# A change to a kernel

A Trainium2 kernel in raw Bass. Each change is traced through the code before it is run; then its result is given, and at the end why.

## The inputs

The reference program's inputs, by name, type and shape:

~~~text
x: float32 [16, 112, 256]
ctx_1024: float32 [16, 375, 256]
L0_attn_Wq: float32 [256, 256]
L0_attn_bq: float32 [256]
L0_attn_Wk: float32 [256, 256]
L0_attn_bk: float32 [256]
L0_attn_Wv: float32 [256, 256]
L0_attn_bv: float32 [256]
L0_attn_Wo: float32 [256, 256]
L0_attn_bo: float32 [256]
L0_attn_relpos_table: float32 [128, 256]
L0_attn_ln_gamma: float32 [256]
L0_attn_ln_beta: float32 [256]
L0_attn_Wrk: float32 [256, 256]
L0_attn_brk: float32 [256]
L0_attn_Wrq: float32 [256, 256]
L0_attn_brq: float32 [256]
L0_xattn_Wq: float32 [256, 256]
L0_xattn_Wk: float32 [256, 256]
L0_xattn_Wv: float32 [256, 256]
L0_xattn_gru_wih: float32 [768, 256]
L0_xattn_gru_whh: float32 [768, 256]
L0_xattn_gru_bih: float32 [768]
L0_xattn_gru_bhh: float32 [768]
L0_xattn_slot_norm_w: float32 [256]
L0_xattn_input_norm_w: float32 [256]
L0_ffn_w_gate: float32 [704, 256]
L0_ffn_w_up: float32 [704, 256]
L0_ffn_w_down: float32 [256, 704]
~~~

## The kernel

This version passes the check below. Parts that the changes do not touch are left out, as marked.

~~~python
from contextlib import ExitStack
import concourse.bass as bass
from concourse import mybir
F32 = mybir.dt.float32
I32 = mybir.dt.int32
ALU = mybir.AluOpType
ACT = mybir.ActivationFunctionType
AX = mybir.AxisListType
P = 128
B, S, D = 16, 112, 256
NH, HD, WIN = 16, 16, 128
M_CTX = 375
I_FF = 704
T = B * S
KT = D // P
HH = NH // 2
BH = B * HH
LN_EPS = 1e-5
NEG = -1.0e30
def decoder_kernel(nc, a, out, debug=None):
    with ExitStack() as ctx:
        ident = ctx.enter_context(nc.sbuf_tensor("ident", [P, P], F32))
        x_tok = ctx.enter_context(nc.sbuf_tensor("x_tok", [S, B, D], F32))
        project_and_attend(nc, a, ident, x_tok)
        if debug == "attn":
            return dump(nc, out, x_tok)
# ... lines 27 to 29 left out
        with ExitStack() as inner:
            w = SlotWeights(nc, inner)
            join_and_fold(nc, a, ident, x_tok, x_T, w)
            if debug == "join":
                return dump(nc, out, x_tok)
            rounds(nc, a, ident, x_T, w, w_gu, w_dn)
        feed_forward(nc, ident, x_tok, x_T, w_gu, w_dn, out)
def after(eng, sem, count):
    if not (isinstance(count, int) and count <= 0):
        eng.wait_ge(sem, count)
def wait_apart(eng, settled, sem, count):
    if isinstance(count, int):
        after(eng, sem, count)
    else:
        count = eng.to_reg(count)
        eng.wait_ge(*settled)
        eng.wait_ge(sem, count)
def steps(eng, n, body, head=1, tail=0):
    for i in range(head):
        body(i)
    with eng.Fori(head, n - tail) as i:
        body(i)
    for i in range(n - tail, n):
        body(i)
def by_pairs(eng, step):
    for b in range(6):
        step(b, b % 2)
    with eng.Fori(3, B // 2 - 2) as n:
        step(2 * n, 0)
        step(2 * n + 1, 1)
    for b in range(B - 4, B):
        step(b, b % 2)
def exists(b):
    return not isinstance(b, int) or 0 <= b < B
# ... lines 64 to 82 left out
def quantise(eng, q, src, done, count, i, before=None):
    if i:
        eng.wait_ge(before or done, count)
    if i == 0:
        ins = eng.tensor_reduce(q.amax[:, :], blocks(src), AX.X, ALU.max, apply_absolute_value=True)
    elif i == 1:
        ins = eng.tensor_scalar(q.scale[:, :], q.amax[:, :], 1.0 / 6.0, 1e-12, ALU.mult, ALU.max)
    elif i == 2:
        ins = eng.reciprocal(q.inv[:, :], q.scale[:, :])
    elif i == 3:
        ins = eng.scalar_tensor_tensor(out=blocks(q.y[:, :]), in0=blocks(src), scalar=SHRINK, in1=over(q.inv, q.parts, q.nb),
                                       op0=ALU.mult, op1=ALU.mult)
    elif i == 4:
        ins = eng.tensor_scalar(q.m[:, :].bitcast(I32), q.y[:, :].bitcast(I32), EXPONENT, None, ALU.bitwise_and)
    elif i == 5:
        ins = eng.tensor_scalar(q.m[:, :], q.m[:, :], 1.0, MAGIC, ALU.max, ALU.mult)
# ... lines 99 to 103 left out
def row(v, parts):
    return v.rearrange("(o n) -> o n", o=1).broadcast_to([parts, v.shape[0]])
def dump(nc, out, t):
    with nc.semaphore("dump_sem") as s, nc.Block() as block:
        @block.sync
        def _(sp):
            sp.dma_start(out.rearrange("b s d -> s b d"), t[:, :, :]).then_inc(s, 16)
            sp.wait_ge(s, 16)
def project_and_attend(nc, a, ident, o_tok):
    with ExitStack() as ctx:
        def sb(name, shape, dt=F32):
            return ctx.enter_context(nc.sbuf_tensor(name, shape, dt))
        def sem(name):
            return ctx.enter_context(nc.semaphore(name))
        q_scr = nc.dram_tensor("q_scratch", [4, P, T], F32, kind="Internal").ap()
        qk_T = sb("qk_T", [P, 4, T])
        v_tok = sb("v_tok", [S, B, NH, HD + 1])
        rel_T = sb("rel_T", [P, 4, 240])
        head_mask = sb("head_mask", [P, HH])
        project(nc, a, ident, qk_T, v_tok, rel_T, head_mask, q_scr)
        attend(nc, ident, qk_T, v_tok, rel_T, head_mask, q_scr, o_tok)
def project(nc, a, ident, qk_T, v_tok, rel_T, head_mask, q_scr):
    PAIR = 2 * S
    NP = B // 2
    with ExitStack() as ctx:
        def sb(name, shape, dt=F32):
            return ctx.enter_context(nc.sbuf_tensor(name, shape, dt))
        def ps(name, shape):
            return ctx.enter_context(nc.psum_tensor(name, shape, F32))
        def sem(name):
            return ctx.enter_context(nc.semaphore(name))
# ... lines 135 to 172 left out
        def _(sp):
            def load(i, slot):
                sp.dma_start(x_in[:, slot], a["x"][bass.ds(2 * i, 2)].rearrange("b s d -> s b d")).then_inc(s_x[slot], 16)
            def store(i):
                sp.wait_ge(s_qke, i + 1)
                sp.dma_start(q_scr[:, :, bass.ds(i * PAIR, PAIR)].rearrange("k p t -> p k t"),
# ... lines 179 to 181 left out
            def two(n):
                for u in range(2):
                    sp.wait_ge(s_tr, 2 * n + u + 1)
                    load(2 * n + u + 2, u)
                    store(2 * n + u)
            steps(sp, NP // 2 - 1, two)
            store(NP - 2)
            store(NP - 1)
            sp.wait_ge(s_scr, 16 * NP)
        @block.gpsimd
        def _(pool):
            pool.memset(ident[:, :], 0.0).then_inc(s_id, 1)
# ... lines 194 to 198 left out
            pool.affine_select(out=ident[:, :], in_=ident[:, :], compare_op=ALU.not_equal, fill=1.0,
# ... lines 200 to 210 left out
        def _(act):
# ... lines 212 to 217 left out
            act.dma_start(v_bias[:, :], row(a["bv"], S)).then_inc(s_w, 16)
            act.dma_start(ln_gb[:, 0], row(a["ln_gamma"], P)).then_inc(s_tab, 16)
            act.dma_start(ln_gb[:, 1], row(a["ln_beta"], P)).then_inc(s_tab, 16)
# ... lines 221 to 225 left out
            act.copy(e_T[:, :, :, :].rearrange("p t k w -> p (t k w)"), tr_ps[:, 0, :]).then_inc(s_rele, 1)
# ... lines 227 to 233 left out
            def pairs(n):
                for u in range(2):
                    i = 2 * n + u
                    act.wait_ge(s_tr, i + 1)
                    after(act, s_mm, i - 1)
                    act.copy(x_T[:, u].rearrange("p k b s -> p (k b s)"), tr_ps[:, u, 0:2 * PAIR]).then_inc(s_te, 1)
            steps(act, NP // 2, pairs)
        @block.tensor
        def _(pe):
            pe.wait_ge(s_id, 2)
            pe.wait_ge(s_rel, 9)
            for t in range(2):
                for k in range(KT):
                    at = (t * KT + k) * P
                    mm = pe.transpose(tr_ps[:, 0, at:at + P], rel_e[:, t, k * P:(k + 1) * P], ident[:, :])
# ... lines 249 to 260 left out
            def turn(i, u, count):
                pe.wait_ge(s_x[u], 16 * count)
                after(pe, s_te, i - 1)
                for b in range(2):
                    for k in range(KT):
                        at = k * PAIR + b * S
                        mm = pe.transpose(tr_ps[:, u, at:at + S], x_in[:, u, b, k * P:(k + 1) * P], ident[0:S, 0:S])
                mm.then_inc(s_tr, 1)
            def multiply(i, u):
                pe.wait_ge(s_te, i + 1)
                after(pe, s_qke, i)
# ... lines 272 to 275 left out
                after(pe, s_ve, i)
# ... lines 277 to 281 left out
            def pairs(n, last=False):
                turn(2 * n + 1, 1, n + 1)
                multiply(2 * n, 0)
                if not last:
# ... lines 286 to 288 left out
            with pe.Fori(1, NP // 2 - 1) as n:
                pairs(n)
            pairs(NP // 2 - 1, last=True)
        @block.vector
        def _(dve):
# ... lines 294 to 302 left out
            for t in range(2):
                dve.tensor_scalar(rel_tab[:, t], rel_tab[:, t], rel_mv[:, t, 0:1], rel_rs[:, t:t + 1],
                                  ALU.subtract, ALU.mult).then_inc(s_rel, 1)
            dve.wait_ge(s_rel, 7)
            dve.tensor_tensor(rel_tab[:, :, :], rel_tab[:, :, :], ln_gb[:, 0:1].broadcast_to([P, 2, D]), ALU.mult).then_inc(s_rel, 1)
# ... lines 308 to 319 left out
            steps(dve, NP, pairs)
def attend(nc, ident, qk_T, v_tok, rel_T, head_mask, q_scr, o_tok):
# ... lines 322 to 324 left out
    with ExitStack() as ctx:
        def sb(name, shape, dt=F32):
            return ctx.enter_context(nc.sbuf_tensor(name, shape, dt))
        def ps(name, shape):
            return ctx.enter_context(nc.psum_tensor(name, shape, F32))
        def sem(name):
            return ctx.enter_context(nc.semaphore(name))
# ... lines 332 to 363 left out
        NT = B
        @block.vector
        def _(dve):
            def spreads(half, base, which):
                src = qk_T[:, 2 * which:2 * which + 2].rearrange("p f (b t) -> p f b t", b=B)[:, half]
                for c in range(NC):
                    g = base + c
                    after(dve, s_rm, g - 3)
                    dve.tensor_tensor(spread[:, c % 4].rearrange("p n (b h) -> p n b h", b=B),
                                      src[:, :, c * NB:(c + 1) * NB].rearrange("p b n -> p n b").unsqueeze(3).broadcast_to([P, NB, B, HH]),
                                      head_mask[:, :].unsqueeze(1).unsqueeze(1).broadcast_to([P, NB, B, HH]),
                                      ALU.mult).then_inc(s_sp, 1)
            def add(t, b, u):
                dve.wait_ge(s_log, t + 1)
                after(dve, s_pt, t - 1)
# ... lines 379 to 385 left out
            def neg_max(t, u):
                dve.wait_ge(s_max, t + 1)
                after(dve, s_exp, t - 1)
                dve.tensor_scalar(neg_top[:, u], top[:, u], -scale, None, ALU.mult).then_inc(s_neg, 1)
            def norm(t, b, half, u):
                dve.wait_ge(s_pv, t + 1)
                after(dve, s_o, t - 1)
                dve.reciprocal(inv[:, u], o_ps[0:S, u, 0:HH * (HD + 1)].rearrange("s (h d) -> s h d", h=HH)[:, :, HD]).then_inc(s_inv, 1)
                dve.wait_ge(s_inv, t + 1)
                dve.tensor_tensor(o_tok[:, b, bass.ds(half * P, P)].rearrange("s (h d) -> s h d", h=HH),
                                  o_ps[0:S, u, 0:HH * (HD + 1)].rearrange("s (h d) -> s h d", h=HH)[:, :, 0:HD],
                                  inv[:, u].unsqueeze(2).broadcast_to([S, HH, HD]), ALU.mult).then_inc(s_o, 1)
            def half_(half):
# ... lines 399 to 409 left out
                def two(n, last=False):
                    t = t0 + 2 * n
                    logits(t + 3, 2 * n + 3, 1)
                    norm(t, 2 * n, half, 0)
                    if not last:
                        logits(t + 4, 2 * n + 4, 0)
                    norm(t + 1, 2 * n + 1, half, 1)
                steps(dve, NT // 2 - 2, two)
                two(NT // 2 - 2, last=True)
                norm(t0 + NT - 2, NT - 2, half, 0)
                norm(t0 + NT - 1, NT - 1, half, 1)
# ... lines 421 to 423 left out
        def _(act):
            def relative(base, dst, half):
                for c in range(NC):
                    g = base + c
                    act.wait_ge(s_rm, g + 1)
                    act.copy(dst[:, c * NB:(c + 1) * NB].rearrange("s n m -> s (n m)"), big[0:S, c % 4, :]).then_inc(s_re, 1)
# ... lines 430 to 434 left out
            def evac(t, u):
                act.wait_ge(s_pt, t + 1)
                after(act, s_pv, t - 1)
                act.copy(prob_T[:, u].rearrange("s (k h) j -> s k (h j)", k=2), pt_ps[0:S, :, 0:4 * S]).then_inc(s_pte, 1)
            for half in range(2):
# ... lines 440 to 447 left out
                def two(n):
                    for u in range(2):
                        evac(t0 + 2 * n + u, u)
                        expo(t0 + 2 * n + 2 + u, u)
                steps(act, NT // 2 - 1, two)
# ... lines 453 to 455 left out
        def _(pool):
            for u in range(2):
                for h in range(HH):
                    pool.tensor_copy(rhs[0:S, u, h], ident[0:S, 0:S]).then_inc(s_one, 1)
            def stage(t, b, u):
                wait_apart(pool, (s_one, 2 * HH), s_log, t - 1)
                pool.tensor_copy(lhs[0:S, u], c2p[:, :, bass.ds(b * HH, HH)].rearrange("s i h -> s h i")).then_inc(s_stage, 1)
            for half in range(2):
# ... lines 464 to 470 left out
                def two(n):
                    for u in range(2):
                        stage(t0 + 2 * n + u, 2 * n + u, u)
                steps(pool, NT // 2, two)
        @block.sync
        def _(sp):
            def rows(t, b, half, u):
                after(sp, s_log, t - 1)
                for dst, f in ((lhs, half), (rhs, 2 + half)):
                    src = q_scr[f].rearrange("(h d) (b t) -> d h b t", d=HD, b=B)[:, :, b]
                    sp.dma_start(dst[S:P, u], src).then_inc(s_rows[u], 16)
            for half in range(2):
                def two(n):
                    for u in range(2):
                        rows(half * NT + 2 * n + u, 2 * n + u, half, u)
                steps(sp, NT // 2, two)
        @block.tensor
        def _(pe):
            def relative(base, which, half):
                for c in range(NC):
                    g = base + c
                    pe.wait_ge(s_sp, g + 1)
                    after(pe, s_re, g - 3)
# ... lines 494 to 499 left out
            def logits(t, u, count):
                pe.wait_ge(s_stage, t + 1)
                pe.wait_ge(s_rows[u], 32 * count)
                after(pe, s_add, t - 1)
# ... lines 504 to 507 left out
            def turn(t, u):
                pe.wait_ge(s_exp, t + 1)
                after(pe, s_pte, t)
                for h in range(HH):
                    mm = pe.transpose(pt_ps[0:S, h // 4, (h % 4) * S:(h % 4 + 1) * S], soft[:, u, h], ident[0:S, 0:S])
                mm.then_inc(s_pt, 1)
            def values(t, b, half, u):
                pe.wait_ge(s_pte, t + 1)
                after(pe, s_o, t - 1)
# ... lines 517 to 520 left out
            for half in range(2):
# ... lines 522 to 533 left out
                def two(n, last=False):
                    turn(t0 + 2 * n + 1, 1)
                    logits(t0 + 2 * n + 3, 1, half0 + n + 2)
                    values(t0 + 2 * n, 2 * n, half, 0)
                    turn(t0 + 2 * n + 2, 0)
                    if not last:
                        logits(t0 + 2 * n + 4, 0, half0 + n + 3)
                    values(t0 + 2 * n + 1, 2 * n + 1, half, 1)
                steps(pe, NT // 2 - 2, two)
                two(NT // 2 - 2, last=True)
                turn(t0 + NT - 1, 1)
                values(t0 + NT - 2, NT - 2, half, 0)
                values(t0 + NT - 1, NT - 1, half, 1)
class SlotWeights:
    def __init__(self, nc, ctx):
        def sb(name, shape):
            return ctx.enter_context(nc.sbuf_tensor(name, shape, F32))
        self.scores = sb("w_scores", [P, KT, D])
        self.gx = sb("w_gx", [P, KT, 3 * D])
        self.gh = sb("w_gh", [P, KT, 3 * D])
        self.b_rz = sb("b_rz", [P, 4])
        self.b_hn = sb("b_hn", [P, KT])
        self.b_in = sb("b_in", [P, KT])
        self.ones = sb("ones_mat", [P, P])
def join_and_fold(nc, a, ident, x_tok, x_T, w):
    NG = 6
    with ExitStack() as ctx:
        def sb(name, shape, dt=F32):
            return ctx.enter_context(nc.sbuf_tensor(name, shape, dt))
        def ps(name, shape):
            return ctx.enter_context(nc.psum_tensor(name, shape, F32))
        def sem(name):
# ... lines 566 to 576 stand in the diff
        in_row = sb("in_row", [P, D])
        bih = sb("bih", [P, NG])
        bhh = sb("bhh", [P, NG])
        neg_half = sb("neg_half", [S, 1])
        x_in = sb("x_again", [S, 2, D])
        o_st = sb("o_staged", [S, 2, D])
        o_T = sb("o_T", [P, 2, KT, S])
        y = sb("y", [S, 2, D])
        y_n = sb("y_normed", [S, 2, D])
        st = sb("y_stats", [S, 2, 6])
        mv = sb("y_mean_var", [S, 2, 2])
        rs = sb("y_rstd", [S, 2, 1])
        f_ps = ps("f_ps", [P, 3, 512])
# ... lines 590 to 598 stand in the diff
        s_x = [sem(f"x_again_in_{i}") for i in range(2)]
        s_st = sem("o_staged_done")
        s_ot = sem("o_transposed")
        s_ote = sem("o_T_ready")
        s_y = sem("wo_multiplied")
        s_xb = sem("x_plus_bo")
        s_ya = sem("y_added")
        s_bn = sem("y_stats_done")
        s_mv = sem("y_mean_var_done")
        s_rs = sem("y_rstd_done")
        s_var = sem("y_var_eps")
        s_yn = sem("y_normed_ready")
        s_cp = sem("x_tok_written")
        s_yt = sem("y_transposed")
        s_yte = sem("x_T_written")
        block = ctx.enter_context(nc.Block())
        @block.sync
# ... lines 616 to 621 stand in the diff
            sp.dma_start(bo[:, :], row(a["bo"], S)).then_inc(s_w, 16)
            with sp.Fori(0, B // 2 - 1) as n:
                for u in range(2):
                    sp.wait_ge(s_ya, 2 * n + u + 1)
                    load(2 * n + u + 2, u)
        @block.gpsimd
        def _(pool):
# ... lines 629 to 673 stand in the diff
                act.copy(o_T[:, u].rearrange("p k s -> p (k s)"), ot_ps[:, 0:KT * S]).then_inc(s_ote, 1)
# ... lines 675 to 708 stand in the diff
                dve.wait_ge(s_ya, b + 1)
                dve.bn_stats(st[:, u], y[:, u]).then_inc(s_bn, 1)
                wait_apart(dve, (s_w, 32), s_bn, b + 1)
# ... lines 712 to 749 stand in the diff
                pe.wait_ge(s_st, b + 1)
                after(pe, s_ote, b)
                for k in range(KT):
                    mm = pe.transpose(ot_ps[:, k * S:(k + 1) * S], o_st[:, u, k * P:(k + 1) * P], ident[0:S, 0:S])
                mm.then_inc(s_ot, 1)
            def project_o(b, u):
                pe.wait_ge(s_ote, b + 1)
                after(pe, s_ya, b - 1)
                for k in range(KT):
                    mm = pe.matmul(y_ps[0:S, u, 0:D], o_T[:, u, k], wo[:, k], start=(k == 0), stop=(k == KT - 1))
                mm.then_inc(s_y, 1)
            def turn_y(b, u):
                pe.wait_ge(s_yn, b + 1)
                after(pe, s_yte, b)
                for k in range(KT):
# ... lines 765 to 783 stand in the diff
    GT = GB * S
    MT, MP = 3, M_CTX // 3
    CH = GB
    R = 3
    RMS_EPS = 1e-6
    with ExitStack() as ctx:
        def sb(name, shape, dt=F32):
            return ctx.enter_context(nc.sbuf_tensor(name, shape, dt))
        def ps(name, shape):
            return ctx.enter_context(nc.psum_tensor(name, shape, F32))
        def sem(name):
            return ctx.enter_context(nc.semaphore(name))
        cn = sb("ctx_rows", [MP, 2, GB * MT, D])
        c_T = sb("ctx_T", [P, 2, KT, GB * MT * MP])
        junk = sb("ctx_squares", [MP, CH, D])
        ssq = sb("ctx_ssq", [MP, 2, CH])
        rstd = sb("ctx_rstd", [MP, 2, CH])
        nhalf = sb("neg_halves", [MP, CH])
        eps = sb("sqrt_eps", [P, 1])
        sq = sb("h_squared", [P, KT, GT])
        rt = sb("h_rms", [P, GT])
        rsb = sb("h_scale", [P, GT])
        q_T = sb("slot_q_T", [P, KT, GT])
        ss = sb("scores", [MP, 2, MT, S])
        mx = sb("score_max", [MP, 2, MT])
        nmx = sb("score_neg_max", [MP, 2, MT])
        ex = sb("score_exp", [MP, 2, MT, S])
        sm = sb("score_sum", [MP, 2, MT])
        rsm = sb("score_rsum", [MP, 2, MT])
        at = sb("slot_attn", [MP, 2, MT, S])
        cs = sb("attn_colsum", [P, 2, S])
        up = sb("slot_update", [P, KT, GB, S])
# ... lines 816 to 866 left out
        def all_rounds(eng, one):
            with eng.Fori(0, G // 2) as gg:
                for c in range(2 * R):
                    one(6 * gg + c, 2 * gg + c // R, c // R, c % R)
# ... lines 871 to 874 left out
        def _(sp):
            def load(g, v):
                sp.dma_start(cn[:, v], ctx_rows[bass.ds(g * GB * M_CTX, GB * M_CTX)].rearrange("(t m) d -> m t d", m=MP)).then_inc(s_ctx[v], 16)
            load(0, 0)
            for i, name in enumerate(("w_gate", "w_up")):
                sp.dma_start(w_gu[:, i * WT:(i + 1) * WT], a[name].rearrange("(t r) d -> r t d", r=WR)).then_inc(s_w, 16)
            sp.dma_start(w_dn[:, :, :], a["w_down"].rearrange("(k p) i -> p k i", p=P)).then_inc(s_w, 16)
            with sp.Fori(0, G // 2) as gg:
                for v in range(2):
                    wait_apart(sp, (s_k, 2), s_h, (2 * gg + v) * R * KT + KT)
# ... lines 885 to 888 left out
        def _(pool):
# ... lines 890 to 892 left out
            def chunk(n, v, k, u):
                wait_apart(pool, (s_k, 2), s_csq, n + 1)
                pool.tensor_scalar(rstd[:, u], ssq[:, u], 1.0 / D, RMS_EPS, ALU.mult, ALU.add).then_inc(s_cvar, 1)
# ... lines 896 to 899 left out
                pool.tensor_tensor(t, t, rstd[:, u].unsqueeze(2).broadcast_to([MP, CH, D]), ALU.mult).then_inc(s_cn, 1)
# ... lines 901 to 904 left out
        def _(act):
            def chunk(n, v, k, u, count):
                act.wait_ge(s_ctx[v], 16 * count)
                after(act, s_crs, n - 1)
# ... lines 909 to 912 left out
            def turned(n, v, k):
                for i in range(2):
                    act.wait_ge(s_ct, 2 * n + i + 1)
                    act.copy(c_T[:, v, :, (k * CH + 2 * i) * MP:(k * CH + 2 * i + 2) * MP],
# ... lines 917 to 922 left out
            def one(rd, g, v, r):
                h = h_of(g)
                wait_apart(act, (s_k, 2), s_h, 2 * rd + KT)
                act.activation(sq[:, :, :], h, ACT.Square).then_inc(s_sq, 1)
                act.wait_ge(s_q, rd + 1)
                act.copy(q_T[:, :, :], gate[:, 1:3, 0:GT]).then_inc(s_qe, 1)
                act.wait_ge(s_ss, rd + 1)
                act.activation(rt[:, :], sc[:, 1, 0:GT], ACT.Sqrt, bias=eps[:, :]).then_inc(s_rt, 1)
                for k in range(KT):
                    act.wait_ge(s_hn, 2 * rd + k + 1)
                    act.activation(hn[:, k], gate[:, 3 if k == 0 else 0, 0:GT], ACT.Identity, scale=0.5,
                                   bias=w.b_hn[:, k:k + 1]).then_inc(s_hne, 1)
                for b in range(GB):
                    act.wait_ge(s_nm, GB * rd + b + 1)
                    for j in range(MT):
                        ins = act.activation(ex[:, b % 2, j], ss[:, b % 2, j], ACT.Exp,
                                             bias=nmx[:, b % 2, j:j + 1], accum_out=sm[:, b % 2, j:j + 1])
                    ins.then_inc(s_ex, 1)
                for k in range(KT):
                    act.wait_ge(s_r, 2 * rd + k + 1)
                    act.activation(tr[:, k], gate[:, 1 + k, 0:GT], ACT.Tanh, scale=0.5, bias=w.b_rz[:, k:k + 1]).then_inc(s_re, 1)
                chunk(rd + 3, 1 - v, r, (3 * v + r + 1) % 2, loads(v))
                for k in range(KT):
                    act.wait_ge(s_xne, 2 * rd + k + 1)
                    act.activation(tn[:, k], tn[:, k], ACT.Tanh, bias=w.b_in[:, k:k + 1]).then_inc(s_n, 1)
                for k in range(KT):
                    act.wait_ge(s_z, 2 * rd + k + 1)
                    act.activation(tz[:, k], sc[:, k, 0:GT], ACT.Tanh, scale=0.5,
                                   bias=w.b_rz[:, 2 + k:3 + k]).then_inc(s_ze, 1)
                turned(rd + 3, 1 - v, r)
            with act.Fori(0, G // 2) as gg:
                def loads(v):
                    return gg + 1 + v
                for c in range(2 * R):
                    one(6 * gg + c, 2 * gg + c // R, c // R, c % R)
        @block.vector
        def _(dve):
            def weight_piece(rd, gg, c):
# ... lines 961 to 968 left out
                dve.tensor_tensor(blocks(piece), blocks(q.y[:, :]), over(q.scale, q.parts, q.nb), ALU.mult).then_inc(s_qw, 1)
            def one(rd, g, v, r, gg):
# ... lines 971 to 973 left out
                def softmax(b):
# ... lines 975 to 977 left out
                    dve.tensor_tensor(ss[:, u], sc[0:MP, u, 0:MT * S].rearrange("m (j s) -> m j s", j=MT),
                                      rsb[0:MP, b * S:(b + 1) * S].unsqueeze(1).broadcast_to([MP, MT, S]), ALU.mult).then_inc(s_ssc, 1)
# ... lines 980 to 982 left out
                    dve.tensor_scalar(nmx[:, u], mx[:, u], -1.0, None, ALU.mult).then_inc(s_nm, 1)
                def attn(b):
# ... lines 985 to 989 left out
                    dve.tensor_tensor(at[:, u], ex[:, u], rsm[:, u].unsqueeze(2).broadcast_to([MP, MT, S]), ALU.mult).then_inc(s_at, 1)
                def update(b):
# ... lines 992 to 998 left out
                    dve.tensor_tensor(up[:, :, b], u_ps[:, u, 0:KT * S].rearrange("p (k s) -> p k s", k=KT),
                                      cs[:, u].unsqueeze(1).broadcast_to([P, KT, S]), ALU.mult).then_inc(s_upe, 1)
# ... lines 1001 to 1014 left out
                for k in range(KT):
                    dve.wait_ge(s_re, 2 * rd + k + 1)
                    dve.wait_ge(s_hne, 2 * rd + k + 1)
                    dve.scalar_tensor_tensor(out=tr[:, k], in0=tr[:, k], scalar=1.0, in1=hn[:, k], op0=ALU.add, op1=ALU.mult).then_inc(s_rh, 1)
# ... lines 1019 to 1025 left out
                for k in range(KT):
                    dve.wait_ge(s_d, 2 * rd + k + 1)
                    dve.wait_ge(s_ze, 2 * rd + k + 1)
                    dve.scalar_tensor_tensor(out=dh[:, k], in0=tz[:, k], scalar=1.0, in1=dh[:, k], op0=ALU.add, op1=ALU.mult).then_inc(s_zd, 1)
                    dve.wait_ge(s_zd, 2 * rd + k + 1)
                    dve.scalar_tensor_tensor(out=h[:, k], in0=dh[:, k], scalar=0.5, in1=tn[:, k], op0=ALU.mult, op1=ALU.add).then_inc(s_h, 1)
            with dve.Fori(0, G // 2) as gg:
                for c in range(2 * R):
                    one(6 * gg + c, 2 * gg + c // R, c // R, c % R, gg)
        @block.tensor
        def _(pe):
            def turn(n, v, k):
                pe.wait_ge(s_cn, n + 1)
                for i in range(2):
                    for kt in range(KT):
                        for t in range(2):
                            mm = pe.transpose(u_ps[:, i, (kt * 2 + t) * MP:(kt * 2 + t + 1) * MP],
                                              cn[:, v, k * CH + 2 * i + t, kt * P:(kt + 1) * P], ident[0:MP, 0:MP])
                    mm.then_inc(s_ct, 1)
            for k in range(R):
                after(pe, s_cte, 2 * k)
# ... lines 1047 to 1052 left out
            def one(rd, g, v, r):
# ... lines 1054 to 1057 left out
                for k in range(KT):
                    pe.wait_ge(s_h, 2 * rd + k + 1)
                    for bank, weights, tile in ((1, w.scores, 0), (2, w.scores, 1), (3, w.gh, 4)):
# ... lines 1061 to 1069 left out
                def scores(b):
# ... lines 1071 to 1090 left out
                scores(0)
                pe.wait_ge(s_rt, rd + 1)
                scores(1)
                gates(gate[:, 1], w.gh, 0, h, True, False)
                update(0)
                scores(2)
                update(1)
                scores(3)
# ... lines 1099 to 1105 left out
                gates(gate[:, 1], w.gx, 0, u, False, True).then_inc(s_r, 1)
                gates(gate[:, 2], w.gx, 1, u, False, True).then_inc(s_r, 1)
                pe.wait_ge(s_hne, 2 * (rd + 1))
                gates(gate[:, 3], w.gx, 4, u, True, True).then_inc(s_xn, 1)
                gates(gate[:, 0], w.gx, 5, u, True, True).then_inc(s_xn, 1)
                for k in range(KT):
                    gates(sc[:, k], w.gx, 2 + k, u, False, True).then_inc(s_z, 1)
                turn(rd + 3, 1 - v, r)
            all_rounds(pe, one)
def feed_forward(nc, ident, x_tok, x_T, w_gu, w_dn, out):
# ... lines 1116 to 1120 left out
    with ExitStack() as ctx:
        def sb(name, shape, dt=F32):
            return ctx.enter_context(nc.sbuf_tensor(name, shape, dt))
        def ps(name, shape):
            return ctx.enter_context(nc.psum_tensor(name, shape, F32))
        def sem(name):
            return ctx.enter_context(nc.semaphore(name))
# ... lines 1128 to 1147 left out
        o_st = sb("out_staged", [S, 2, D])
# ... lines 1149 to 1153 left out
        s_c = sem("ffn_constants")
        s_wt = sem("weights_transposed")
        s_we = sem("weights_T_ready")
        s_st = sem("slots_staged")
# ... lines 1158 to 1183 left out
        def _(sp):
            def two(n):
                for u in range(2):
                    b = 2 * n + u
                    sp.wait_ge(s_o, b + 1)
                    sp.dma_start(out[b], o_st[:, u]).then_inc(s_out[u], 16)
            with sp.Fori(0, B // 2) as n:
                two(n)
            for u in range(2):
                sp.wait_ge(s_out[u], 16 * (B // 2))
        @block.gpsimd
        def _(pool):
            pool.memset(nhalf[:, :], -0.5).then_inc(s_c, 1)
            pool.wait_ge(s_c, 1)
# ... lines 1198 to 1203 left out
            def scale_x(b, u):
# ... lines 1205 to 1207 left out
                after(pool, s_tx, b - 1)
                pool.tensor_tensor(blocks(xq[:, u]), blocks(qx[u].y[:, :]), over(qx[u].scale, S, qx[u].nb), ALU.mult).then_inc(s_xq, 1)
            def scale_h(b, u):
                quantise(pool, qh[u], None, s_ph, H_STEPS * (b + 1), H_STEPS, before=s_qh)
                pool.wait_ge(s_ph, b + 1)
                after(pool, s_th, b - 1)
                pool.tensor_tensor(blocks(hq[:, u]), blocks(qh[u].y[:, :]), over(qh[u].scale, S, qh[u].nb), ALU.mult).then_inc(s_hq, 1)
# ... lines 1215 to 1227 left out
            pow3(B - 2, 0)
            pow3(B - 1, 1)
        @block.scalar
        def _(act):
            def stage(b, u):
                wait_apart(act, (s_c, 1), s_ts, b - 1)
                act.copy(st[:, u], x_T[:, :, bass.ds(b * S, S)]).then_inc(s_st, 1)
            def xq_out(b, u):
                act.wait_ge(s_tx, b + 1)
                after(act, s_gu, b - 1)
                act.copy(xq_T[:, u].rearrange("p k s -> p (k s)"), xq_ps[:, 0:KT * S]).then_inc(s_xe, 1)
            def silu(b, u):
                act.wait_ge(s_gu, b + 1)
                after(act, s_hh, b - 1)
                act.activation(sg[:, u, 0:512], gu_ps[0:S, 0, :], ACT.Silu)
                act.activation(sg[:, u, 512:I_FF], gu_ps[0:S, 1, 0:I_FF - 512], ACT.Silu).then_inc(s_sg, 1)
            def hq_out(b, u):
                act.wait_ge(s_th, b + 1)
                after(act, s_dn, b - 1)
                act.copy(hq_T[:, u, 0:4].rearrange("p t s -> p (t s)"), hq_ps[:, 0, 0:4 * S])
                act.copy(hq_T[:, u, 4], hq_ps[:, 1, 0:S])
                act.copy(hq_T[0:LAST, u, 5], hq_ps[0:LAST, 1, S:2 * S]).then_inc(s_he, 1)
            stage(0, 0)
            stage(1, 1)
            for i in range(2):
                for k in range(KT):
                    for half in range(2):
                        n = (i * KT + k) * 2 + half
                        act.wait_ge(s_wt, n + 1)
                        act.copy(wgu_T[:, k, i * I_FF + half * 4 * WR:i * I_FF + (half + 1) * 4 * WR],
                                 hq_ps[:, half, 0:4 * WR]).then_inc(s_we, 1)
            for t in range(IT):
                h = P if t < IT - 1 else LAST
                act.wait_ge(s_wt, 8 + t + 1)
                act.copy(wdn_T[0:h, t], hq_ps[0:h, t % 2, 0:D]).then_inc(s_we, 1)
            xq_out(0, 0)
            stage(2, 0)
            def step(b, u):
# ... lines 1266 to 1268 left out
                if exists(b + 3):
                    stage(b + 3, 1 - u)
# ... lines 1271 to 1273 left out
            hq_out(B - 2, 0)
            hq_out(B - 1, 1)
        @block.vector
        def _(dve):
            def start(i, b, u, s_in, y, sums, s_y, stat, mv, rs, s_v):
                if i == 0:
                    dve.wait_ge(s_in, b + 1)
                    dve.tensor_tensor(y[:, u], sums[0:S, 0:D], x_tok[:, b], ALU.add).then_inc(s_y, 1)
                elif i == 1:
                    dve.wait_ge(s_y, 3 * b + 1)
                    dve.bn_stats(stat[:, u], y[:, u]).then_inc(s_y, 1)
                elif i == 2:
                    wait_apart(dve, (s_ts, 1), s_y, 3 * b + 2)
                    dve.bn_aggr(mv[:, u], stat[:, u]).then_inc(s_y, 1)
                else:
                    dve.wait_ge(s_y, 3 * b + 3)
                    dve.tensor_scalar(rs[:, u], mv[:, u, 1:2], LN_EPS, None, ALU.add).then_inc(s_v, 1)
# ... lines 1291 to 1294 left out
            def end2(b, u):
                dve.wait_ge(s_p2, b + 1)
                dve.tensor_scalar(x_tok[:, b], y2[:, u], mv2[:, u, 0:1], rs2[:, u], ALU.subtract, ALU.mult).then_inc(s_x2, 1)
                wait_apart(dve, (s_ts, 1), s_x2, b + 1)
                after(dve, s_xq, b - 1)
            def quant_x(i, b, u):
                quantise(dve, qx[u], x_tok[:, b], s_qx, X_STEPS * b + i, i)
            def hidden(b, u):
                dve.wait_ge(s_sg, b + 1)
                dve.tensor_tensor(hh[:, u, 0:1024 - I_FF], sg[:, u, 0:1024 - I_FF], gu_ps[0:S, 1, I_FF - 512:512], ALU.mult)
                dve.tensor_tensor(hh[:, u, 1024 - I_FF:I_FF], sg[:, u, 1024 - I_FF:I_FF], gu_ps[0:S, 2, 0:N2 - 1024], ALU.mult).then_inc(s_hh, 1)
            def quant_h(i, b, u):
                if i == 0:
                    dve.wait_ge(s_hh, b + 1)
                    after(dve, s_hq, b - 1)
                quantise(dve, qh[u], hh[:, u], s_qh, H_STEPS * b + i, i)
            def end3(b, u):
                dve.wait_ge(s_p3, b + 1)
                if isinstance(b, int):
                    after(dve, s_out[u], 16 * (b // 2))
                else:
                    dve.wait_ge(s_out[u], (b - u) * 8)
                dve.tensor_scalar(o_st[:, u], y3[:, u], mv3[:, u, 0:1], rs3[:, u], ALU.subtract, ALU.mult).then_inc(s_o, 1)
# ... lines 1318 to 1342 left out
            end3(B - 3, 1)
            for b in (B - 2, B - 1):
# ... lines 1345 to 1348 left out
        def _(pe):
            def turn_s(b, u):
                pe.wait_ge(s_st, b + 1)
                if isinstance(b, int) and b < 2:
                    after(pe, s_y2, b)
                else:
                    pe.wait_ge(s_xe, b - 1)
                for k in range(KT):
                    mm = pe.transpose(s_ps[0:S, k * P:(k + 1) * P], st[:, u, k], ident[:, :])
                mm.then_inc(s_ts, 1)
            def turn_x(b, u):
                pe.wait_ge(s_xq, b + 1)
                pe.wait_ge(s_y2, 3 * min(b + 1, B - 1) + 1 if isinstance(b, int) else 3 * b + 4)
                for k in range(KT):
                    mm = pe.transpose(xq_ps[:, k * S:(k + 1) * S], xq[:, u, k * P:(k + 1) * P], ident[0:S, 0:S])
                mm.then_inc(s_tx, 1)
            def gate_up(b, u):
                pe.wait_ge(s_xe, b + 1)
                after(pe, s_hh, b)
# ... lines 1368 to 1371 left out
            def turn_h(b, u):
                pe.wait_ge(s_hq, b + 1)
                after(pe, s_he, b)
                for t in range(IT):
                    h = P if t < IT - 1 else LAST
                    mm = pe.transpose(hq_ps[0:h, t // 4, (t % 4) * S:(t % 4 + 1) * S], hq[:, u, t * P:t * P + h], ident[0:S, 0:S])
                mm.then_inc(s_th, 1)
            def down(b, u):
                pe.wait_ge(s_he, b + 1)
                after(pe, s_y3, 3 * (b - 2) + 1 if exists(b - 2) else 0)
# ... lines 1382 to 1386 left out
            for i in range(2):
                for k in range(KT):
                    for half in range(2):
                        n = (i * KT + k) * 2 + half
                        after(pe, s_we, n - 1)
# ... lines 1392 to 1445 left out
~~~

## The check

Each version is built for the chip and then run in the instruction-level simulator with its race detector on. The run must end, and the outputs must be finite and agree with the reference within bounds. A version can fail by a data race, a semaphore race, a deadlock, NaN or inf, wrong values, a read of memory that it has not written, or a refusal by the build. The simulator fills memory that was never written with NaN and refuses most reads of bytes that still belong to an earlier tile.

## Change 1, to the kernel above

~~~diff
--- before.py
+++ after.py
@@ -566,11 +566,11 @@
             return ctx.enter_context(nc.semaphore(name))
         wo = sb("wo", [P, KT, D])
         bo = sb("bo_row", [S, D])
+        wih = sb("wih", [P, NG, D])
+        whh = sb("whh", [P, NG, D])
         wq = sb("slot_wq", [P, KT, D])
         wk = sb("slot_wk", [P, KT, D])
         wv = sb("slot_wv", [P, KT, D])
-        wih = sb("wih", [P, NG, D])
-        whh = sb("whh", [P, NG, D])
         wih_T = sb("wih_T", [P, KT, 3 * D])
         slot_w = sb("slot_w", [P, KT])
         in_w = sb("in_w", [P, KT])
@@ -590,9 +590,13 @@
         ot_ps = ps("ot_ps", [P, 512])
         y_ps = ps("y_ps", [P, 2, 512])
         yt_ps = ps("yt_ps", [P, 512])
+        banks = (f_ps[:, 0:2], y_ps)
         s_w = sem("join_weights_in")
+        s_tw = sem("gate_and_score_weights_in")
         s_fw = sem("fold_weights_in")
+        s_rw = sem("row_weights_in")
         s_f = sem("fold_multiplied")
+        s_fs = sem("scores_folded")
         s_fe = sem("fold_evacuated")
         s_fb = sem("fold_biases")
         s_c = sem("join_constants")
@@ -616,6 +620,10 @@
         def _(sp):
             def load(b, u):
                 sp.dma_start(x_in[:, u], a["x"][b]).then_inc(s_x[u], 16)
+            sp.dma_start(wih[:, :, :], a["xgru_wih"].rearrange("(k p) n -> p k n", p=P)).then_inc(s_tw, 16)
+            sp.dma_start(wq[:, :, :], a["xWq"].rearrange("(k p) n -> p k n", p=P)).then_inc(s_tw, 16)
+            for t, v in ((slot_w[:, :], a["xslot_norm_w"]), (in_row[:, :], row(a["in_row"], P))):
+                sp.dma_start(t, v).then_inc(s_rw, 16)
             load(0, 0)
             load(1, 1)
             sp.dma_start(wo[:, :, :], a["Wo"].rearrange("(k p) n -> p k n", p=P)).then_inc(s_w, 16)
@@ -629,45 +637,41 @@
             pool.memset(neg_half[:, :], -0.5).then_inc(s_c, 1)
             pool.memset(w.ones[:, :], 1.0).then_inc(s_c, 1)
             pool.wait_ge(s_c, 1)
-            def stage(b, u):
-                wait_apart(pool, (s_c, 2), s_ot, b - 1)
-                pool.tensor_copy(o_st[:, u], x_tok[:, b]).then_inc(s_st, 1)
-            def finish(b, u):
+            def power(b, u):
                 pool.wait_ge(s_var, b + 1)
                 pool.tensor_tensor(rs[:, u], rs[:, u], neg_half[:, :], ALU.pow).then_inc(s_rs, 1)
+            def write(b, u):
                 wait_apart(pool, (s_c, 2), s_yn, b + 1)
                 pool.tensor_copy(x_tok[:, b], y_n[:, u]).then_inc(s_cp, 1)
-            stage(0, 0)
+            power(0, 0)
             def two(n, last=False):
-                stage(2 * n + 1, 1)
-                finish(2 * n, 0)
+                power(2 * n + 1, 1)
+                write(2 * n, 0)
                 if not last:
-                    stage(2 * n + 2, 0)
-                finish(2 * n + 1, 1)
-            two(0)
-            with pool.Fori(1, B // 2 - 1) as n:
-                two(n)
+                    power(2 * n + 2, 0)
+                write(2 * n + 1, 1)
+            steps(pool, B // 2 - 1, two)
             two(B // 2 - 1, last=True)
         @block.scalar
         def _(act):
-            act.dma_start(wih[:, :, :], a["xgru_wih"].rearrange("(k p) n -> p k n", p=P)).then_inc(s_fw, 16)
-            act.dma_start(whh[:, :, :], a["xgru_whh"].rearrange("(k p) n -> p k n", p=P)).then_inc(s_fw, 16)
-            for t, v in ((wq, "xWq"), (wk, "xWk"), (wv, "xWv")):
-                act.dma_start(t[:, :, :], a[v].rearrange("(k p) n -> p k n", p=P)).then_inc(s_fw, 16)
-            act.dma_start(slot_w[:, :], a["xslot_norm_w"]).then_inc(s_fw, 16)
+            act.dma_start(whh[:, :, :], a["xgru_whh"].rearrange("(k p) n -> p k n", p=P)).then_inc(s_tw, 16)
+            act.dma_start(wk[:, :, :], a["xWk"].rearrange("(k p) n -> p k n", p=P)).then_inc(s_tw, 16)
+            act.dma_start(wv[:, :, :], a["xWv"].rearrange("(k p) n -> p k n", p=P)).then_inc(s_fw, 16)
             act.dma_start(in_w[:, :], a["xinput_norm_w"]).then_inc(s_fw, 16)
-            act.dma_start(in_row[:, :], row(a["in_row"], P)).then_inc(s_fw, 16)
             act.dma_start(bih[:, :], a["xgru_bih"]).then_inc(s_fw, 16)
             act.dma_start(bhh[:, :], a["xgru_bhh"]).then_inc(s_fw, 16)
             for k in range(KT):
                 for i, dst in enumerate((wih_T, w.gh)):
                     act.wait_ge(s_f, 2 * k + i + 1)
-                    act.copy(dst[:, k].rearrange("p (n m) -> p n m", n=2), f_ps[:, 0:2, 0:3 * P]).then_inc(s_fe, 1)
-            act.wait_ge(s_fw, 10 * 16)
+                    act.copy(dst[:, k].rearrange("p (n m) -> p n m", n=2), banks[i][:, :, 0:3 * P]).then_inc(s_fe, 1)
+            act.wait_ge(s_fw, 4 * 16)
             for k in range(KT):
                 act.wait_ge(s_f, 5 + k)
-                act.activation(w.gx[:, k].rearrange("p (n m) -> p n m", n=2), f_ps[:, 0:2, 0:3 * P], ACT.Copy,
+                act.activation(w.gx[:, k].rearrange("p (n m) -> p n m", n=2), banks[k][:, :, 0:3 * P], ACT.Copy,
                                scale=in_w[:, k:k + 1]).then_inc(s_fe, 1)
+            def stage(b, u):
+                wait_apart(act, (s_fw, 4 * 16), s_ot, b - 1)
+                act.copy(o_st[:, u], x_tok[:, b]).then_inc(s_st, 1)
             def one(b, u):
                 act.wait_ge(s_ot, b + 1)
                 after(act, s_y, b - 1)
@@ -675,34 +679,42 @@
             def back(b):
                 wait_apart(act, (s_fw, 10 * 16), s_yt, b + 1)
                 act.copy(x_T[:, :, bass.ds(b * S, S)], yt_ps[:, 0:KT * S].rearrange("p (k s) -> p k s", k=KT)).then_inc(s_yte, 1)
+            stage(0, 0)
+            stage(1, 1)
             one(0, 0)
             def two(n, last=False):
+                if not last:
+                    stage(2 * n + 2, 0)
                 one(2 * n + 1, 1)
+                if not isinstance(n, int) or n:
+                    back(2 * n - 1)
+                if not last:
+                    stage(2 * n + 3, 1)
+                    one(2 * n + 2, 0)
                 back(2 * n)
-                if not last:
-                    one(2 * n + 2, 0)
-                back(2 * n + 1)
             two(0)
             with act.Fori(1, B // 2 - 1) as n:
                 two(n)
             two(B // 2 - 1, last=True)
+            back(B - 1)
         @block.vector
         def _(dve):
-            dve.wait_ge(s_fw, 10 * 16)
+            dve.wait_ge(s_fw, 4 * 16)
             dve.tensor_tensor(w.b_rz[:, :], bih[:, 0:4], bhh[:, 0:4], ALU.add).then_inc(s_fb, 1)
             dve.tensor_scalar(w.b_hn[:, :], bhh[:, 4:6], 0.5, None, ALU.mult).then_inc(s_fb, 1)
             dve.tensor_copy(w.b_in[:, :], bih[:, 4:6]).then_inc(s_fb, 1)
             dve.wait_ge(s_fb, 1)
             dve.tensor_scalar(w.b_rz[:, :], w.b_rz[:, :], 0.5, None, ALU.mult).then_inc(s_fb, 1)
+            dve.wait_ge(s_rw, 32)
+            dve.wait_ge(s_fs, 1)
             for k in range(KT):
-                dve.wait_ge(s_f, 7 + k)
-                dve.scalar_tensor_tensor(out=w.scores[:, k], in0=f_ps[:, 2, 0:D], scalar=slot_w[:, k:k + 1],
-                                         in1=in_row[:, :], op0=ALU.mult, op1=ALU.mult).then_inc(s_fe, 1)
+                dve.scalar_tensor_tensor(out=w.scores[:, k], in0=f_ps[:, 2, k * D:(k + 1) * D], scalar=slot_w[:, k:k + 1],
+                                         in1=in_row[:, :], op0=ALU.mult, op1=ALU.mult).then_inc(s_fb, 1)
             dve.wait_ge(s_w, 32)
             def xb(b, u, count):
                 dve.wait_ge(s_x[u], 16 * count)
                 dve.tensor_tensor(x_in[:, u], x_in[:, u], bo[:, :], ALU.add).then_inc(s_xb, 1)
-            def norm(b, u):
+            def start(b, u):
                 dve.wait_ge(s_xb, b + 1)
                 dve.wait_ge(s_y, b + 1)
                 dve.tensor_tensor(y[:, u], y_ps[0:S, u, 0:D], x_in[:, u], ALU.add).then_inc(s_ya, 1)
@@ -712,38 +724,47 @@
                 dve.bn_aggr(mv[:, u], st[:, u]).then_inc(s_mv, 1)
                 dve.wait_ge(s_mv, b + 1)
                 dve.tensor_scalar(rs[:, u], mv[:, u, 1:2], LN_EPS, None, ALU.add).then_inc(s_var, 1)
+            def finish(b, u):
                 dve.wait_ge(s_rs, b + 1)
                 after(dve, s_yt, b - 1)
                 after(dve, s_cp, b - 1)
                 dve.tensor_scalar(y_n[:, u], y[:, u], mv[:, u, 0:1], rs[:, u], ALU.subtract, ALU.mult).then_inc(s_yn, 1)
-            def two(n):
-                xb(2 * n, 0, n + 1)
-                norm(2 * n, 0)
-                xb(2 * n + 1, 1, n + 1)
-                norm(2 * n + 1, 1)
-            steps(dve, B // 2, two)
+            xb(0, 0, 1)
+            xb(1, 1, 1)
+            start(0, 0)
+            def two(n, last=False):
+                start(2 * n + 1, 1)
+                finish(2 * n, 0)
+                if not last:
+                    xb(2 * n + 2, 0, n + 2)
+                    start(2 * n + 2, 0)
+                finish(2 * n + 1, 1)
+                if not last:
+                    xb(2 * n + 3, 1, n + 2)
+            steps(dve, B // 2 - 1, two)
+            two(B // 2 - 1, last=True)
         @block.tensor
         def _(pe):
-            pe.wait_ge(s_fw, 10 * 16)
+            pe.wait_ge(s_tw, 4 * 16)
             for k in range(KT):
                 for i, src in enumerate((wih, whh)):
-                    after(pe, s_fe, 2 * k + i)
+                    after(pe, s_fe, 2 * k + i - 1)
                     for j in range(NG):
-                        mm = pe.transpose(f_ps[:, j // 3, (j % 3) * P:(j % 3 + 1) * P], src[:, j, k * P:(k + 1) * P], ident[:, :])
+                        mm = pe.transpose(banks[i][:, j // 3, (j % 3) * P:(j % 3 + 1) * P], src[:, j, k * P:(k + 1) * P], ident[:, :])
                     mm.then_inc(s_f, 1)
-            pe.wait_ge(s_fe, 4)
+                if k == 0:
+                    for kq in range(KT):
+                        for e in range(KT):
+                            mm = pe.matmul(f_ps[:, 2, kq * D:(kq + 1) * D], wq[:, e, kq * P:(kq + 1) * P], wk[:, e, :],
+                                           start=(e == 0), stop=(e == KT - 1))
+                    mm.then_inc(s_fs, 1)
+            pe.wait_ge(s_fw, 4 * 16)
             for k in range(KT):
-                pe.wait_ge(s_fe, 4 + k)
+                pe.wait_ge(s_fe, 3 + k)
                 for n in range(2):
                     for e in range(KT):
-                        mm = pe.matmul(f_ps[:, n, 0:3 * P], wv[:, e, k * P:(k + 1) * P], wih_T[:, e, n * 3 * P:(n + 1) * 3 * P],
+                        mm = pe.matmul(banks[k][:, n, 0:3 * P], wv[:, e, k * P:(k + 1) * P], wih_T[:, e, n * 3 * P:(n + 1) * 3 * P],
                                        start=(e == 0), stop=(e == KT - 1))
-                mm.then_inc(s_f, 1)
-            for k in range(KT):
-                if k:
-                    pe.wait_ge(s_fe, 7)
-                for e in range(KT):
-                    mm = pe.matmul(f_ps[:, 2, 0:D], wq[:, e, k * P:(k + 1) * P], wk[:, e, :], start=(e == 0), stop=(e == KT - 1))
                 mm.then_inc(s_f, 1)
             pe.wait_ge(s_w, 32)
             def turn_o(b, u):
@@ -765,19 +786,23 @@
                     mm = pe.transpose(yt_ps[:, k * S:(k + 1) * S], y_n[:, u, k * P:(k + 1) * P], ident[0:S, 0:S])
                 mm.then_inc(s_yt, 1)
             turn_o(0, 0)
+            pe.wait_ge(s_fe, 6)
             project_o(0, 0)
             def two(n, last=False):
                 turn_o(2 * n + 1, 1)
+                if not isinstance(n, int) or n:
+                    turn_y(2 * n - 1, 1)
                 project_o(2 * n + 1, 1)
+                if not last:
+                    turn_o(2 * n + 2, 0)
                 turn_y(2 * n, 0)
                 if not last:
-                    turn_o(2 * n + 2, 0)
                     project_o(2 * n + 2, 0)
-                turn_y(2 * n + 1, 1)
             two(0)
             with pe.Fori(1, B // 2 - 1) as n:
                 two(n)
             two(B // 2 - 1, last=True)
+            turn_y(B - 1, 1)
 def rounds(nc, a, ident, x_T, w, w_gu, w_dn):
     GB = 4
     G = B // GB
~~~

### Trace

1. Hunks in order.
   - Allocation: `wih`, `whh` move ahead of `wq`, sizes unchanged.
   - Names: `banks = (f_ps[:, 0:2], y_ps)` and new semaphores `s_tw`, `s_rw`, `s_fs`.
   - Sync: loads `wih`, `wq` on `s_tw`, and `slot_w`, `in_row` on `s_rw`.
   - Pool: `stage` removed, `finish` split into `power` and `write`, loop regrouped.
   - Scalar: fewer loads on `s_fw`, evacuation from `banks[i]`, `stage` added, loop reordered with `back` a step later.
   - Vector: waits on `s_fw`, `s_rw`, `s_fs`; scores from both halves of bank `f_ps[:, 2]`; `norm` split into `start` and `finish`.
   - Tensor: `s_tw` wait, alternating banks, scores moved early, `s_fe` counts altered, `turn_y` delayed.

2. Load counts. `s_tw`: `wih`, `wq` from sync and `whh`, `wk` from scalar, 4 × 16 = 64; the tensor queue waits `4 * 16`. `s_rw`: two loads, 32; the vector waits 32. `s_w`: `wo`, `bo`, 32. `s_fw`: `wv`, `in_w`, `bih`, `bhh`, 64. The waits in scalar, vector and tensor rewritten to `4 * 16` need all four. Each waits for the full total of its semaphore, so partial completions of several DMAs cannot satisfy it early, which is the hazard the Trainium skill's DMA page describes for shared semaphores.

3. Does the fold overwrite a bank before evacuation? Transposes k=0: i=0 into `f_ps[:, 0:2]` (s_f 1), i=1 into `y_ps` (s_f 2), no wait required. k=1, i=0 waits `s_fe` 1, the copy from `banks[0]`; i=1 waits 2, the copy from `banks[1]`. The gx product k=0 waits 3: the third copy is `wih_T[:, 1]` out of `banks[0]`, so both the bank and all of `wih_T` are ready. k=1 waits 4, freeing `banks[1]`. The products bring `s_f` to 5 and 6, and scalar waits `5 + k`. `pe.wait_ge(s_fe, 6)` stands before `project_o(0, 0)` reuses `y_ps`. Closed.

4. Do the two score groups in bank `f_ps[:, 2]` damage each other? kq=0 runs start then stop over columns 0..255, then kq=1 starts over 256..511. The Trainium skill's PSUM page says a start clears the bits, not data, of the bank; group 0 is already finished, so its values stay. 2 × 256 fp32 is exactly 2 KiB. The vector engine waits `s_fs` 1, incremented by the last matmul, and matmuls complete in program order. No later instruction in this block writes that bank. Its reads also have `slot_w` and `in_row` by `s_rw` 32. The score increments now go to `s_fb`, whose only printed wait is for 1, before them. `s_fe` thus has one producer, scalar, with a total of 6. Closed.

5. Staging on scalar. `stage(0, 0)` and `stage(1, 1)` fill both `o_st` slots. `stage(2n+2, 0)` waits `s_ot` 2n+1, so transpose 2n has read slot 0; `stage(2n+3, 1)` waits 2n+2. Can Pool's write to `x_tok[:, b]` precede its staging? Writing needs `s_yn` b+1, which needs `s_y`, hence `s_ot`, hence `s_st` for b. Closed. The copy is SBUF to SBUF with a legal engine.

6. Vector pipeline. `xb(0)`, `xb(1)`, `start(0)`; trip 0: `start(1)`, `finish(0)`, `xb(2, 0, 2)`, `start(2)`, `finish(1)`, `xb(3, 1, 2)`. `start(2)` waits `s_xb` 3, reached by xb 0, 1, 2. Slot 0 has its second load at count 32, sent after `s_ya` 1. For a middle trip n=3, `xb(8, 0, 5)` waits 80, five loads of slot 0, correct. The last, `two(7, last=True)`, runs `start(15)`, `finish(14)`, `finish(15)`. `rs[:, 0]` is rewritten by `start(2)` only after `finish(0)` waited `s_rs` 1 and read it. `y_n` slots wait `s_yt` and `s_cp` at b-1, so the previous occupant b-2 is released on both readers. Closed.

7. Pool: `power(0)`, then `power(1)`, `write(0)`, `power(2)`, `write(1)`. `power(2)` needs `s_var` 3, from `start(2)`, which follows only `finish(0)`, needing `s_rs` 1. There is no cycle. `neg_half` is covered by `pool.wait_ge(s_c, 1)`.

8. Scalar against tensor for trip 0. Scalar: `stage(2)`, `one(1)`, `stage(3)`, `one(2)`, `back(0)`. Tensor: `turn_o(1)`, `project_o(1)`, `turn_o(2)`, `turn_y(0)`, `project_o(2)`. `one(2)` waits `s_ot` 3 from `turn_o(2)`, which needs `s_ote` 2 from `one(1)` and `s_st` 3. `back(0)` needs `s_yt` 1. The order itself advances.

9. Which waits still carry the old total? The context line in `back` reads `wait_apart(act, (s_fw, 10 * 16), s_yt, b + 1)`, unchanged. Does the 160 get waited for? In `wait_apart`, an integer count takes only `after(eng, sem, count)`, so `back(0)` skips `s_fw`. A non-integer count executes `eng.wait_ge(*settled)`, that is `s_fw >= 160`.

10. Is that branch reached? `with act.Fori(1, B // 2 - 1) as n` is `Fori(1, 7)`, six trips. In the first, `stage(2 * n + 2, 0)` waits `s_fw` 64 and passes; `one(2 * n + 1, 1)` passes when tensor has done `turn_o(3)`. Then `not isinstance(n, int)` selects `back(2 * n - 1)`, with a register count. Scalar waits for `s_fw` 160.

11. Could another increment lift `s_fw` beyond 64? The semaphore is local to `join_and_fold`, and its sync, Pool, scalar, vector and tensor bodies are printed by the diff and its context; only four `.then_inc(s_fw, 16)` remain. `s_tw` (64) and `s_rw` (32) took the other six loads. The wait cannot be met.

12. Consequence: at n=1 the tensor queue issues `turn_o(3)`, `turn_y(1)` with `s_yte` 1 from `back(0)`, `project_o(3)`, `turn_o(4)`, then `turn_y(2)` waits `s_yte` 2. That increment belongs to the stuck `back(1)`. Vector, Pool and sync follow into waits on later items. The block never ends.

13. Weighing: the folds, PSUM sharing and slot reuse close, with no race found ahead of this point. The stale `10 * 16` in `back` is met on every schedule in the first dynamic scalar trip. The forecast is a hang in `join_and_fold`, with scalar waiting on `s_fw` at 64 for 160.

Verdict before the run: it deadlocks (chance of passing: 2 in 100).

### Result

The version deadlocked.

~~~text
DeadlockException: Deadlock detected!
simulate(): machine quiescent with 12 timeline(s) still parked — deadlock:
  The program has branches, so an instruction said to be still to come may never run.
  Core 0: ACT is stuck at I-3346 (EventSemaphore, just before kernel.py:681): fold_weights_in (Sem139) is 64 and must be >= 160. Everything found on this core that adds to it has run; ACT I-3293 (DMACopy, kernel.py:662) is the last in program order.
  Core 0: PL is stuck at I-3268 (TensorTensor, kernel.py:642): y_var_eps (Sem157) is 4 and must be >= 5. DVE I-3460 (TensorScalarPtr, kernel.py:726) adds 1 on each pass of its loop, and DVE is stuck in that loop at I-3479; 2 more instructions would add to it.
  Core 0: DVE is stuck at I-3479 (TensorTensor, kernel.py:720): wo_multiplied (Sem151) is 4 and must be >= 5. PE I-3606 (Matmult, kernel.py:780) adds 1 on each pass of its loop, and PE is stuck in that loop at I-3615; 2 more instructions would add to it.
  Core 0: SP is stuck at I
~~~

## Trying a fix

Steps 9 to 11 found it: ACT is stuck with `fold_weights_in` at 64 and needed at 160, the `10 * 16` left in `back`. The repair needs the new total, `4 * 16`. No other printed wait on `s_fw` keeps the old one. The message is cut at SP.

~~~diff
--- before.py
+++ after.py
@@ -678,5 +678,5 @@
                 act.copy(o_T[:, u].rearrange("p k s -> p (k s)"), ot_ps[:, 0:KT * S]).then_inc(s_ote, 1)
             def back(b):
-                wait_apart(act, (s_fw, 10 * 16), s_yt, b + 1)
+                wait_apart(act, (s_fw, 4 * 16), s_yt, b + 1)
                 act.copy(x_T[:, :, bass.ds(b * S, S)], yt_ps[:, 0:KT * S].rearrange("p (k s) -> p k s", k=KT)).then_inc(s_yte, 1)
             stage(0, 0)
~~~

Four loads add 64 to `s_fw`, so `back(1)` passes and `s_yte` reaches 2 for `turn_y(2)`. The middle trips then advance in order, and the last trip runs `back(13)`, `back(14)` and `back(15)` against matching `turn_y` calls. No allocation or order changes. The remaining risk is a race or wrong value in later trips or in the rounds, which the hang kept from running; the slot waits counted for those trips close. Chance of passing: 91 in 100.

The patched version passed the check.

The run confirms that `4 * 16` lets the program end with right values and no race reported; the patched version was not run on a chip. It cures the fault and gives up nothing: no overlap and no part of the change. The forecast's "the last trip runs `back(13)`, `back(14)` and `back(15)`" is inexact: `two(B // 2 - 1, last=True)` runs the first two, and `back(B - 1)` stands after it.

## Why change 1 failed

The deciding rule comes from the code: a wait above the total of all increments never ends. Before change 1 the line in `back` was satisfiable because ten loads stood on `s_fw`. A chip would hang too, since the Trainium skill's hang page names unsatisfiable semaphore waits as a cause; not run there.

The trace in hindsight. The forecast before the run and its cause were right. Steps 9 to 11 decided it. Step 12's chain fits the printed values: four `project_o` done, `s_y` 4 and `s_var` 4.

Recounted: `s_tw` 64, `s_rw` 32, `s_fw` 64, `s_fe` 6, `s_f` 6, six dynamic trips, `xb(8, 0, 5)` waiting 80. The patched version supports the closures in steps 3 to 8, since it differs only in this total; it does not settle them for a chip. No second fault showed. No deciding step rested on left-out lines.

To carry over. When a change moves DMA loads from one semaphore to others, search for every wait on the old semaphore, including a settled pair passed to a helper that uses it only for register counts, and compare each with the new total.
